# Graph attention layer followed by shared and top-two routed expert feed-forward

A Trainium2 kernel in raw Bass, and a series of changes to it. Each change is traced through the code, then its result is given.

Five engine streams, ordered only by counted semaphores, first process 16 row tiles of 128 tokens through layer norm, attention and routing, with float32r operands split into a high part "h" and a low part "l" so that `product` takes three passes. The tensor engine writes into eight PSUM banks, the scalar engine copies out the high parts and applies `Exp` and `Silu`, and the vector engine subtracts to obtain the low parts and does the masking and routing. Pool computes `rstd`, scatters token rows into `slots` and adds every expert tile to `acc` by an indirect accumulating DMA. The expert phase runs 16 tiles of the shared expert and then a count of routed tiles read from `table`, while rows are loaded into `e_x` ahead of use. Sync loads the weights, and at the end it waits on `e_x_in` and `added` before it copies `acc` to `out`.

## The inputs

The reference program's inputs, by name, type and shape:

~~~text
x: float32 [2048, 512]
adj: float32 [2048, 2048]
L0_gnn_W_q: float32 [512, 512]
L0_gnn_b_q: float32 [512]
L0_gnn_W_k: float32 [512, 512]
L0_gnn_b_k: float32 [512]
L0_gnn_W_v: float32 [512, 512]
L0_gnn_b_v: float32 [512]
L0_ffn_Wr: float32 [512, 8]
L0_ffn_Wg_s: float32 [512, 1024]
L0_ffn_Wu_s: float32 [512, 1024]
L0_ffn_Wd_s: float32 [1024, 512]
L0_ffn_Wg: float32 [8, 512, 1024]
L0_ffn_Wu: float32 [8, 512, 1024]
L0_ffn_Wd: float32 [8, 1024, 512]
~~~

## The kernel

This version passes the check below. Parts that the changes do not touch are left out, as marked.

~~~python
from contextlib import ExitStack
import concourse.bass as bass
from concourse import mybir
F32 = mybir.dt.float32
F32R = mybir.dt.float32r
I32 = mybir.dt.int32
U32 = mybir.dt.uint32
ALU = mybir.AluOpType
ACT = mybir.ActivationFunctionType
AX = mybir.AxisListType.X
P = 128
LN_EPS = 1e-5
MASKED = -10000.0
def gnn_moe(nc, x, adj, w_q, b_q, w_k, b_k, w_v, b_v, w_r, wg_s, wu_s, wd_s, wg, wu, wd, out):
    T, D = x.shape
    E, _, F = wg.shape
    NT = T // P
    DC = D // P
    FC = F // P
    KB = T // 512
    KG = T // 512
    SCALE = 1.0 / float(D) ** 0.5
    STAGES = E + 1
    MAX_TILES = NT + 2 * T // P + E
    SLOT_TILES = MAX_TILES + 2
    ROW = D + 2
    assert D == 512 and F == 1024 and E == 8 and NT == 16
    acc = nc.dram_tensor("acc", [T + P, D], F32, kind="Internal").ap()
    tokens = nc.dram_tensor("tokens", [T, ROW], F32, kind="Internal").ap()
    slots = nc.dram_tensor("slots", [(SLOT_TILES - NT) * P, ROW], F32, kind="Internal").ap()
    with ExitStack() as ctx:
        BASE = 16512
        def at(name, offset, shape, dtype=F32):
            return nc.alloc_sbuf_tensor_at(name, shape, dtype, offset=BASE + offset)
        K = 1024
        ctx.enter_context(nc.sbuf_tensor("arena", [P, 207 * K], mybir.dt.uint8))
        xnT = {"h": at("xnT_h", 0, [P, DC, T], F32R), "l": at("xnT_l", 32 * K, [P, DC, T], F32R)}
        v = {"h": at("v_h", 64 * K, [P, NT, D], F32R), "l": at("v_l", 96 * K, [P, NT, D], F32R)}
        A = {"h": at("A_h", 128 * K, [P, DC, D], F32R), "l": at("A_l", 136 * K, [P, DC, D], F32R)}
# ... lines 40 to 75 left out
        def keep(name, shape, dtype=F32):
            n = 4
            for k in shape[1:]:
                n *= k
            t = at(name, small[0], shape, dtype)
            small[0] += -(-n // 32) * 32
            assert small[0] <= 207 * K
            return t
# ... lines 84 to 136 left out
        bank = [ctx.enter_context(nc.psum_tensor(f"bank{n}", [P, 512], F32)) for n in range(8)]
        sems = {}
        def sem(name):
            if name not in sems:
                sems[name] = ctx.enter_context(nc.semaphore(name))
            return sems[name]
        def wait(eng, name, value):
            if isinstance(value, int) and value <= 0:
                return
            eng.wait_ge(sem(name), value)
        def wait_apart(eng, name, value):
            wait(eng, name, value)
            if not isinstance(value, int):
                eng.sem_inc(sem(f"waits_{eng.engine.name}"), 1)
        def rows(a, t):
            return a[bass.ds(t * P, P), :]
        PASSES = (("h", "h"), ("h", "l"), ("l", "h"))
        def product(pe, o, lhs, rhs, chunks, first=True, last=True):
            n = 0
            for c in chunks:
                for a, b in PASSES:
                    n += 1
                    mm = pe.matmul(o, lhs(a, c), rhs(b, c), start=first and n == 1,
                                   stop=last and n == 3 * len(chunks))
            return mm
        block = ctx.enter_context(nc.Block())
        SPLIT_GU = 2 * DC
        SPLIT_DN = 4
        UNPLACED = 2
        EARLY = 12
        def queries_follow(j, b, nxt):
            return nxt and b == 0 and (not isinstance(j, int) or j + 1 < NT // 2)
        @block.sync
        def _(sp):
            sp.dma_start(bqk[:, 0, :], b_q.rearrange("(p c) -> p c", c=DC)).then_inc(sem("in_b"), 16)
            sp.dma_start(bqk[:, 1, :], b_k.rearrange("(p c) -> p c", c=DC)).then_inc(sem("in_b"), 16)
            sp.dma_start(wk_raw[:], w_k.rearrange("(p c) n -> p c n", c=DC)).then_inc(sem("in_wk"), 16)
            sp.dma_start(wq_raw[:], w_q.rearrange("(p c) n -> p c n", c=DC)).then_inc(sem("in_wq"), 16)
            sp.dma_start(wv_raw[:], w_v.rearrange("(c p) n -> p c n", p=P)).then_inc(sem("in_wv"), 16)
            sp.dma_start(bv_row[:], b_v.rearrange("(a n) -> a n", a=1).broadcast_to([P, D])).then_inc(sem("in_bv"), 16)
            sp.dma_start(w_r_sb[:], w_r.rearrange("(c p) e -> p c e", p=P)).then_inc(sem("in_wr"), 16)
            def load_x(t, b):
                sp.dma_start(x_t[:, b, :], rows(x, t)).then_inc(sem(f"x_in{b}"), 16)
            load_x(0, 0)
            load_x(1, 1)
# ... lines 182 to 186 left out
            wait(sp, "wv_turned", DC)
            sp.dma_start(adj_t[:], rows(adj, 0)).then_inc(sem("adj_in"), 16)
            def attention_step(i, b, after):
                if not isinstance(i, int) or i < NT - 1:
                    wait(sp, "scored", 4 * i + 4)
                    sp.dma_start(adj_t[:], rows(adj, i + 1)).then_inc(sem("adj_in"), 16)
                if not isinstance(i, int) or i < NT:
                    wait(sp, "x1_done", i - 1)
                    sp.dma_start(x_t[:, b, :], rows(x, i)).then_inc(sem(f"xr_in{b}"), 16)
                if after:
                    wait(sp, "x1_done", i)
                    sp.dma_start(rows(acc, i - 1), x1[:]).then_inc(sem("x1_out"), 16)
                    wait(sp, "x2_done", i)
                    wait(sp, "x2meta", i)
                    sp.dma_start(rows(tokens, i - 1), x2row[:]).then_inc(sem("x2_out"), 16)
            attention_step(0, 0, False)
            attention_step(1, 1, True)
# ... lines 204 to 209 left out
            for m, w in enumerate((wg_s, wu_s)):
                sp.dma_start(gu_raw[0][m][:], w.rearrange("(c p) f -> p c f", p=P)).then_inc(sem("gu_in"), 16)
            attention_step(NT, 0, True)
            wait(sp, "ranked", NT)
            wait(sp, "x1_out", 16 * NT)
            wait(sp, "x2_out", 16 * NT)
            sp.wait_ge(sem("pad_out"), 16 * (SLOT_TILES - NT + 1))
            sp.dma_start(dn_raw[:], wd_s.rearrange("(c p) d -> p c d", p=P)).then_inc(sem("dn_in"), 16)
            sp.dma_start(e_x[:], rows(tokens, 0)).then_inc(sem("e_x_in"), 16)
            def load_send(t, k):
                sp.dma_start(send[:, k, :], rows(tokens, t)).then_inc(sem(f"send_in{k}"), 16)
            for k in range(4):
                load_send(k // 2, k)
            with sp.Fori(1, NT // 2) as j:
                for k in range(4):
                    sp.wait_ge(sem(f"sent{k}"), j * 16)
                    load_send(2 * j + k // 2, k)
            for k in range(4):
                sp.wait_ge(sem(f"sent{k}"), NT // 2 * 16)
            wait(sp, "table", 1)
            def load_gate_up(e, s):
                for m, w in enumerate((wg, wu)):
                    sp.dma_start(gu_raw[s][m][:], w[bass.ds(e, 1), :, :].rearrange("e (c p) f -> p (e c) f", p=P)).then_inc(sem("gu_in"), 16)
            def load_down(e):
                wait(sp, "dn_l", SPLIT_DN * (e + 1))
                sp.dma_start(dn_raw[:], wd[bass.ds(e, 1), :, :].rearrange("e (c p) d -> p (e c) d", p=P)).then_inc(sem("dn_in"), 16)
            load_gate_up(0, 1)
            load_down(0)
            wait(sp, "up_done", NT)
            load_gate_up(1, 0)
            load_down(1)
            with sp.Fori(1, E // 2) as j:
                for s in range(2):
                    e = 2 * j + s
                    end = sp.value_load(table[0:1, bass.ds(e, 1)], min_val=NT, max_val=MAX_TILES)
                    wait(sp, "up_done", end)
                    load_gate_up(e, 1 - s)
                    load_down(e)
            n_tiles = sp.value_load(table[0:1, E + 1:E + 2], min_val=NT, max_val=MAX_TILES)
            wait(sp, "e_x_in", n_tiles * 16 + 32)
            wait(sp, "added", n_tiles * 16)
            half = T // 2
            sp.dma_start(out[0:half, :], acc[0:half, :]).then_inc(sem("out"), 16)
            sp.dma_start(out[half:T, :], acc[half:T, :]).then_inc(sem("out"), 16)
            sp.wait_ge(sem("out"), 32)
        @block.gpsimd
        def _(pool):
            pool.memset(ident[:], 0.0).then_inc(sem("pz"), 1)
            pool.memset(before[:], 1.0).then_inc(sem("pz"), 1)
            pool.memset(ones[:], 1.0).then_inc(sem("consts"), 1)
            pool.memset(neg_half[:], -0.5).then_inc(sem("consts"), 1)
            pool.memset(base[:], 0.0).then_inc(sem("consts"), 1)
            pool.iota(iota8[:], pattern=[[1, E]], base=0, channel_multiplier=0,
                      allow_small_or_imprecise_dtypes=True).then_inc(sem("consts"), 1)
            pool.iota(tok[:], pattern=[[P, NT]], base=0, channel_multiplier=1).then_inc(sem("tok"), 1)
            pool.wait_ge(sem("pz"), 2)
            pool.affine_select(out=ident[:], in_=ident[:], compare_op=ALU.not_equal, fill=1.0, base=0,
                               pattern=[[-1, P]], channel_multiplier=1).then_inc(sem("consts"), 1)
            pool.affine_select(out=before[:], in_=before[:], compare_op=ALU.is_gt, fill=0.0, base=0,
                               pattern=[[1, P]], channel_multiplier=-1).then_inc(sem("consts"), 1)
            pool.memset(padrow[:, 0:D + 1], 0.0).then_inc(sem("pad"), 1)
            pool.iota(padrow[:, D + 1:ROW].bitcast(I32), pattern=[[0, 1]], base=T, channel_multiplier=1).then_inc(sem("pad"), 1)
            def power(n):
                wait(pool, "var", n)
                pool.tensor_tensor(rstd[:], var_e[:], neg_half[:], ALU.pow).then_inc(sem("rstd"), 1)
# ... lines 275 to 277 left out
                    power(t + 1)
                    pool.wait_ge(sem("xT1_l"), t + 1)
                    pool.tensor_copy(xnT["l"][:, :, bass.ds(t * P, P)],
                                     xT1["l"][:, b, :, :].bitcast(F32)).then_inc(sem("xnT_l"), 1)
            pool.wait_ge(sem("pad"), 2)
            pool.dma_start(acc[T:T + P, :], padrow[:, 0:D]).then_inc(sem("pad_out"), 16)
            with pool.Fori(0, SLOT_TILES - NT) as t:
                pool.dma_start(rows(slots, t), padrow[:]).then_inc(sem("pad_out"), 16)
            pool.wait_ge(sem("tok"), 1)
            with pool.Fori(0, NT) as t:
                wait_apart(pool, "x2_out", t * 16)
                pool.memset(x2row[:, D:D + 1], 1.0).then_inc(sem("x2meta0"), 1)
                pool.wait_ge(sem("x2meta0"), t + 1)
                pool.tensor_copy(x2row[:, D + 1:ROW].bitcast(I32), tok[:, bass.ds(t, 1)]).then_inc(sem("x2meta"), 1)
                power(NT + t + 1)
            def add(g):
                wait_apart(pool, "y_done", g + 1)
                pool.indirect_dma_start(acc, bass.IndirectOffsetOnAxis(ap=meta[:, 1:2].bitcast(I32), axis=0),
                                        y[:], None, compute_op=ALU.add).then_inc(sem("added"), 16)
                pool.wait_ge(sem("added"), g * 16 + 16)
            pool.wait_ge(sem("pad_out"), 16 * (SLOT_TILES - NT + 1))
            with pool.Fori(0, UNPLACED) as g:
                add(g)
            pool.wait_ge(sem("table"), 1)
            with pool.Fori(0, NT // 2) as j:
                add(j + UNPLACED)
                for k in range(4):
                    n = 4 * j + k
                    t = 2 * j + k // 2
                    pool.wait_ge(sem(f"send_in{k}"), j * 16 + 16)
                    pool.tensor_copy(send[:, k, D:D + 1], routes[:, bass.ds(t, 1), 2 * E + 2 + k % 2]).then_inc(sem("addressed"), 1)
                    pool.tensor_copy(idx[:, k:k + 1], pos_i[:, k % 2, bass.ds(t, 1)]).then_inc(sem("addressed"), 1)
                    wait_apart(pool, "addressed", 2 * n + 2)
                    pool.indirect_dma_start(slots, bass.IndirectOffsetOnAxis(ap=idx[:, k:k + 1], axis=0),
                                            send[:, k, :], None).then_inc(sem(f"sent{k}"), 16)
            n_tiles = pool.value_load(table[0:1, E + 1:E + 2], min_val=NT, max_val=MAX_TILES)
            with pool.Fori(NT // 2 + UNPLACED, n_tiles) as g:
                add(g)
        @block.tensor
        def _(pe):
            pe.wait_ge(sem("consts"), 6)
            pe.wait_ge(sem("in_wv"), 16)
            for c in range(DC):
                for o in range(DC):
# ... lines 322 to 339 left out
            pe.wait_ge(sem("c2_done"), 2)
            def before_attention(t, b, this, prev):
                if this:
                    wait(pe, "ln1_done", t + 1)
                    wait(pe, "xT1_l", t - 1)
                    for c in range(DC):
                        mm = pe.transpose(bank[b][:, c * P:(c + 1) * P], xn[:, b, c * P:(c + 1) * P], ident[:])
                    mm.then_inc(sem("xn_turned"), 1)
                if prev:
                    wait(pe, "xT1_l", t)
                    wait(pe, "v_f_done", t - 2)
                    product(pe, bank[3 - b][:], lambda a, c: xT1[a][:, 1 - b, c, :],
                            lambda b_, c: wvT[b_][:, c, :], range(DC)).then_inc(sem("v_ps"), 1)
                    wait(pe, "sq_done", t - 2)
                    for n in range(2 * DC):
                        mm = pe.matmul(bank[5 - b][:, 0:2], xT1["hl"[n // DC]][:, 1 - b, n % DC, :],
                                       c2[:, n % DC, :], start=n == 0, stop=n == 2 * DC - 1)
                    mm.then_inc(sem("sq_ps"), 1)
            before_attention(0, 0, True, False)
            before_attention(1, 1, True, True)
            with pe.Fori(1, NT // 2) as j:
                before_attention(2 * j, 0, True, True)
                before_attention(2 * j + 1, 1, True, True)
            before_attention(NT, 0, False, True)
            def queries(j, half):
                for c in range(2):
                    m = 2 * half + c
                    mm = product(pe, bank[7][:, c * 256:(c + 1) * 256], lambda a, d: A[a][:, d, m * P:(m + 1) * P],
                                 lambda b, d: xnT[b][:, d, bass.ds(j * 256, 256)], range(DC))
                mm.then_inc(sem("y_ps"), 1)
            def scores(i, b, n):
                wait(pe, "scored", 4 * (i - 1) + n + 1)
                product(pe, bank[n][:], lambda a, c: yT[a][:, c, b * P:(b + 1) * P],
                        lambda b_, c: xnT[b_][:, c, n * 512:(n + 1) * 512], range(DC)).then_inc(sem("scores"), 1)
            def turn(i, b, g):
                wait(pe, "exp_done", i + 1)
                wait(pe, "pT_l", 4 * i + g - 1)
                for c in range(4):
                    k = 4 * g + c
                    mm = pe.transpose(bank[4 + g % 2][:, c * P:(c + 1) * P], sc[:, b, k * P:(k + 1) * P], ident[:])
                mm.then_inc(sem("p_turned"), 1)
            def attend(i, g):
                wait(pe, "pT_l", 4 * i + g + 1)
                if g == 0:
                    wait(pe, "relu_done", i)
                product(pe, bank[6][:], lambda a, c: pT[a][:, g % 2, c * P:(c + 1) * P],
                        lambda b, c: v[b][:, 4 * g + c, :], range(4), first=g == 0, last=g == 3
                        ).then_inc(sem("attended"), 1)
            def attention_step(j, b, this=True, nxt=True, prev=True):
                i = 2 * j + b
                if nxt:
# ... lines 391 to 428 left out
                if prev:
# ... lines 430 to 433 left out
                    pe.matmul(bank[7][:, 0:E], before[:], both[:], start=True, stop=True)
                    pe.matmul(bank[7][:, E:2 * E], ones[:], both[:], start=True, stop=True).then_inc(sem("counted"), 1)
            pe.wait_ge(sem("xnT_h"), NT)
            pe.wait_ge(sem("xnT_l"), NT)
# ... lines 438 to 453 left out
            def turn_rows(g):
                wait(pe, "e_x_in", g * 16 + 16)
                wait(pe, "e_xT_l", g)
                for c in range(DC):
                    mm = pe.transpose(bank[7][:, c * P:(c + 1) * P], e_x[:, c * P:(c + 1) * P], ident[:])
                mm.then_inc(sem("x_turned"), 1)
            def expert_tile(g, s):
                def project(m, f, read):
                    wait(pe, read, g)
                    n = 2 * f + m
                    return product(pe, bank[n][:], lambda a, c: e_xT[a][:, c, :],
                                   lambda b, c: (gu_h if b == "h" else gu_l)[s][m][:, c, f * 512:(f + 1) * 512], range(DC))
                def turn_hidden(f):
                    wait(pe, f"hid{f}", g + 1)
                    wait(pe, f"hT_l{f}", g)
                    for c in range(4):
                        mm = pe.transpose(bank[4 + f][:, c * P:(c + 1) * P], hid[:, f, c * P:(c + 1) * P], ident[:])
                    mm.then_inc(sem(f"h_turned{f}"), 1)
                def down(chunks):
                    return product(pe, bank[6][:], lambda a, c: hT[a][:, c, :],
                                   lambda b, c: (dn_h if b == "h" else dn_l)[:, c, :], chunks,
                                   first=chunks[0] == 0, last=chunks[-1] == FC - 1)
                wait(pe, "e_xT_l", g + 1)
                project(0, 0, "silu0").then_inc(sem("gate0"), 1)
                project(1, 0, "hid0").then_inc(sem("up0"), 1)
                project(0, 1, "silu1").then_inc(sem("gate1"), 1)
                turn_hidden(0)
                project(1, 1, "hid1").then_inc(sem("up_done"), 1)
                wait(pe, "hT_l0", g + 1)
                wait(pe, "y_done", g)
                down(range(0, 2))
                turn_hidden(1)
                down(range(2, 4))
                turn_rows(g + 1)
                wait(pe, "hT_l1", g + 1)
                down(range(4, FC)).then_inc(sem("down_done"), 1)
            turn_rows(0)
            pe.wait_ge(sem("gu_l"), SPLIT_GU)
            pe.wait_ge(sem("dn_l"), SPLIT_DN)
            with pe.Fori(0, NT) as g:
                expert_tile(g, 0)
            pe.wait_ge(sem("table"), 1)
            with pe.Fori(0, E // 2) as j:
                for k in range(2):
                    e = 2 * j + k
                    first = pe.value_load(table[0:1, bass.ds(e + 1, 1)], min_val=NT, max_val=MAX_TILES)
                    end = pe.value_load(table[0:1, bass.ds(e + 2, 1)], min_val=NT, max_val=MAX_TILES)
                    wait_apart(pe, "gu_l", e * SPLIT_GU + 2 * SPLIT_GU)
                    wait_apart(pe, "dn_l", e * SPLIT_DN + 2 * SPLIT_DN)
                    with pe.Fori(first, end) as g:
                        expert_tile(g, 1 - k)
        @block.scalar
        def _(act):
            def copy(o, i, scale=None):
                return act.activation(o, i, ACT.Copy) if scale is None else act.activation(o, i, ACT.Copy, scale=scale)
            act.wait_ge(sem("in_wk"), 16)
            copy(wk["h"][:], wk_raw[:]).then_inc(sem("wqk_h"), 1)
            act.wait_ge(sem("in_wq"), 16)
# ... lines 512 to 519 left out
            act.wait_ge(sem("wqk_l"), 2)
            def before_attention(t, b, this, prev):
                if this:
                    wait(act, "xn_turned", t + 1)
                    wait(act, "sq_ps", t - 1)
                    wait(act, "xnT_h", t - 1)
                    wait(act, "xT1_l", t - 1)
                    copy(xT1["h"][:, b, :, :], bank[b][:].rearrange("p (c q) -> p c q", c=DC)).then_inc(sem("xT1_h"), 1)
                    wait(act, "xT1_h", t + 1)
                    copy(xnT["h"][:, :, bass.ds(t * P, P)], xT1["h"][:, b, :, :].bitcast(F32)).then_inc(sem("xnT_h"), 1)
                if prev:
                    wait(act, "v_f_done", t)
                    copy(v["h"][:, bass.ds(t - 1, 1), :], v_f[:, 1 - b:2 - b, :]).then_inc(sem("v_h"), 1)
            before_attention(0, 0, True, False)
            before_attention(1, 1, True, True)
            with act.Fori(1, NT // 2) as j:
                before_attention(2 * j, 0, True, True)
                before_attention(2 * j + 1, 1, True, True)
            before_attention(NT, 0, False, True)
            def queries(n, half):
                wait(act, "yT_f", n + 1)
                copy(yT["h"][:, 2 * half:2 * half + 2, :], y_f[:]).then_inc(sem("yT_h"), 1)
            def probabilities(i, b):
                wait(act, "nmx_done", i + 1)
                act.activation(sc[:, b, :], sc[:, b, :], ACT.Exp, bias=nmx[:, b:b + 1],
                               accum_out=den[:, b:b + 1]).then_inc(sem("exp_done"), 1)
            def group(i, g):
                n = 4 * i + g
                wait(act, "p_turned", n + 1)
                wait(act, "attended", n - 1)
                wait(act, "pT_l", n - 1)
                copy(pT["h"][:, g % 2, :], bank[4 + g % 2][:]).then_inc(sem("pT_h"), 1)
            def attention_step(j, b, this=True, nxt=True, prev=True):
                i = 2 * j + b
                if prev:
# ... lines 555 to 593 left out
            def split_gate_up(stage, s):
                wait(act, "gu_in", stage * 32 + 32)
                for m in range(2):
                    for c in range(DC):
                        copy(gu_h[s][m][:, c, :], gu_raw[s][m][:, c, :]).then_inc(sem("gu_h"), 1)
            def split_down(stage, first):
                wait(act, "dn_in", stage * 16 + 16)
                wait(act, "down_done", first)
                for c in range(SPLIT_DN):
                    k = FC // SPLIT_DN
                    copy(dn_h[:, c * k:(c + 1) * k, :], dn_raw[:, c * k:(c + 1) * k, :]).then_inc(sem("dn_h"), 1)
            def turned_rows(g):
                wait(act, "x_turned", g + 1)
                wait(act, "up_done", g)
                wait(act, "e_xT_l", g)
                copy(e_xT["h"][:], bank[7][:].rearrange("p (c q) -> p c q", c=DC)).then_inc(sem("e_xT_h"), 1)
            def expert_tile(g, source, row):
                for f in range(2):
                    wait(act, f"gate{f}", g + 1)
                    wait(act, f"hid{f}", g)
                    act.activation(sil[:, f, :], bank[2 * f][:], ACT.Silu).then_inc(sem(f"silu{f}"), 1)
                for f in range(2):
                    wait(act, f"h_turned{f}", g + 1)
                    wait(act, "down_done", g)
                    wait(act, f"hT_l{f}", g)
                    copy(hT["h"][:, 4 * f:4 * f + 4, :], bank[4 + f][:].rearrange("p (c q) -> p c q", c=4)
                         ).then_inc(sem(f"hT_h{f}"), 1)
                turned_rows(g + 1)
                wait(act, "meta_next", g + 2)
                act.dma_start(e_x[:], rows(source, row)).then_inc(sem("e_x_in"), 16)
                wait(act, "down_done", g + 1)
                wait(act, "meta", g + 1)
                wait(act, "added", g * 16)
                copy(y[:], bank[6][:], scale=meta[:, 0:1]).then_inc(sem("y_done"), 1)
            split_gate_up(0, 0)
            split_down(0, 0)
            turned_rows(0)
            wait(act, "meta_next", 1)
            act.dma_start(e_x[:], rows(tokens, 1)).then_inc(sem("e_x_in"), 16)
            with act.Fori(0, EARLY) as g:
                expert_tile(g, tokens, g + 2)
            split_gate_up(1, 1)
            with act.Fori(EARLY, NT - 2) as g:
                expert_tile(g, tokens, g + 2)
            for k in range(4):
                act.wait_ge(sem(f"sent{k}"), NT // 2 * 16)
            expert_tile(NT - 2, slots, 0)
            expert_tile(NT - 1, slots, 1)
            act.wait_ge(sem("table"), 1)
            with act.Fori(0, E // 2) as j:
                for k in range(2):
                    e = 2 * j + k
                    first = act.value_load(table[0:1, bass.ds(e + 1, 1)], min_val=NT, max_val=MAX_TILES)
                    end = act.value_load(table[0:1, bass.ds(e + 2, 1)], min_val=NT, max_val=MAX_TILES)
                    when = act.value_load(table[0:1, bass.ds(e + 16, 1)], min_val=0, max_val=MAX_TILES)
                    split_down(e + 1, first)
                    with act.Fori(first, end) as g:
                        expert_tile(g, slots, g + 2 - NT)
                        with act.If(g == when):
                            split_gate_up(e + 2, k)
        @block.vector
        def _(dve):
            def minus(o, a, b):
                return dve.tensor_tensor(o, a, b.bitcast(F32), ALU.subtract)
            dve.wait_ge(sem("consts"), 6)
            dve.wait_ge(sem("in_b"), 32)
            for c in range(DC):
                dve.tensor_scalar(bk_rep[:, c, :], ones[:], bqk[:, 1, c:c + 1], None, ALU.mult).then_inc(sem("bk_rep"), 1)
            for n, (w, raw) in enumerate(((wk, wk_raw), (wq, wq_raw))):
                dve.wait_ge(sem("wqk_h"), n + 1)
# ... lines 664 to 672 left out
            dve.wait_ge(sem("c1_done"), 2 * DC + 1)
            dve.tensor_copy(c2[:, :, 0], c2_raw[:]).then_inc(sem("c2_done"), 1)
            dve.wait_ge(sem("c2_done"), 1)
            minus(c2[:, :, 1], c2_raw[:], c2[:, :, 0]).then_inc(sem("c2_done"), 1)
            for c in range(DC):
                dve.wait_ge(sem("A_h"), c + 1)
                minus(A["l"][:, c, :], bank[c][:], A["h"][:, c, :]).then_inc(sem("A_done"), 1)
            def statistics(a, n):
                dve.bn_stats(stat[:], a).then_inc(sem("stat"), 1)
                wait_apart(dve, "stat", n)
                dve.bn_aggr(mv[:], stat[:]).then_inc(sem("mean_var"), 1)
                dve.wait_ge(sem("mean_var"), n)
                dve.tensor_scalar(var_e[:], mv[:, 1:2], LN_EPS, None, ALU.add).then_inc(sem("var"), 1)
                dve.wait_ge(sem("rstd"), n)
            dve.wait_ge(sem("in_bv"), 16)
            def before_attention(t, b, this, prev, j):
                if this:
                    dve.wait_ge(sem(f"x_in{b}"), j * 16 + 16)
                    wait(dve, "xn_turned", t - 1)
                    statistics(x_t[:, b, :], t + 1)
                    dve.tensor_scalar(xn[:, b, :], x_t[:, b, :], mv[:, 0:1], rstd[:, 0:1], ALU.subtract,
                                      ALU.mult).then_inc(sem("ln1_done"), 1)
                    wait(dve, "xT1_h", t + 1)
                    wait(dve, "xnT_l", t - 1)
                    wait(dve, "sq_ps", t - 1)
                    minus(xT1["l"][:, b, :, :], bank[b][:].rearrange("p (c q) -> p c q", c=DC),
                          xT1["h"][:, b, :, :]).then_inc(sem("xT1_l"), 1)
                if prev:
                    wait(dve, "v_ps", t)
                    wait(dve, "v_h", t - 2)
                    wait(dve, "v_l", t - 2)
                    dve.tensor_tensor(v_f[:, 1 - b, :], bank[3 - b][:], bv_row[:], ALU.add).then_inc(sem("v_f_done"), 1)
                    wait(dve, "sq_ps", t)
                    wait(dve, "sq_done", t - 1)
                    dve.tensor_reduce(tsum[:], bank[5 - b][:, 0:2], AX, ALU.add).then_inc(sem("sq_sum"), 1)
                    wait(dve, "sq_sum", t)
                    dve.tensor_scalar(s_q[:, bass.ds(t - 1, 1)], tsum[:], bb[:, 0:1], SCALE, ALU.add,
                                      ALU.mult).then_inc(sem("sq_done"), 1)
                    wait(dve, "v_h", t)
                    minus(v["l"][:, bass.ds(t - 1, 1), :], v_f[:, 1 - b:2 - b, :],
                          v["h"][:, bass.ds(t - 1, 1), :]).then_inc(sem("v_l"), 1)
            before_attention(0, 0, True, False, 0)
            before_attention(1, 1, True, True, 0)
            with dve.Fori(1, NT // 2) as j:
                before_attention(2 * j, 0, True, True, j)
                before_attention(2 * j + 1, 1, True, True, j)
            before_attention(NT, 0, False, True, NT // 2)
            def queries(n, half):
                wait(dve, "y_ps", n + 1)
                wait(dve, "yT_h", n)
                wait(dve, "yT_l", n)
                for c in range(2):
                    m = 2 * half + c
                    ins = dve.tensor_scalar(y_f[:, c, :], bank[7][:, c * 256:(c + 1) * 256], c1[:, m:m + 1], SCALE,
                                            ALU.add, ALU.mult)
                ins.then_inc(sem("yT_f"), 1)
                wait(dve, "yT_h", n + 1)
                minus(yT["l"][:, 2 * half:2 * half + 2, :], y_f[:], yT["h"][:, 2 * half:2 * half + 2, :]).then_inc(sem("yT_l"), 1)
            def mask(i, b, n):
                wait(dve, "scores", 4 * i + n + 1)
                if n == 0:
                    wait(dve, "adj_in", i * 16 + 16)
                    wait(dve, "p_turned", 4 * (i - 1))
                dve.scalar_tensor_tensor(out=sc[:, b, n * 512:(n + 1) * 512], in0=bank[n][:], scalar=s_q[:, bass.ds(i, 1)],
                                         in1=adj_t[:, n * 512:(n + 1) * 512], op0=ALU.add, op1=ALU.mult
                                         ).then_inc(sem("scored"), 1)
            def fill_zeros(i, b, n):
                part = sc[:, b, n * 512:(n + 1) * 512]
                wait(dve, "scored", 4 * i + n + 1)
                wait(dve, "filled", 4 * i + n)
                dve.tensor_scalar(fill[:], part, 0.0, MASKED, ALU.is_equal, ALU.mult).then_inc(sem("zeros"), 1)
                if n == 0:
                    wait(dve, "nmx_done", i)
                wait_apart(dve, "zeros", 4 * i + n + 1)
                dve.tensor_tensor_reduce(out=part, in0=part, in1=fill[:], scale=1.0, scalar=-3.0e38, op0=ALU.add,
                                         op1=ALU.max, accum_out=mx4[:, n:n + 1]).then_inc(sem("filled"), 1)
            def row_max(i, b):
                wait(dve, "filled", 4 * i + 4)
                wait(dve, "exp_done", i - 1)
                dve.tensor_reduce(nmx[:, b:b + 1], mx4[:], AX, ALU.max, negate=True).then_inc(sem("nmx_done"), 1)
            def group(i, g):
                n = 4 * i + g
                wait(dve, "pT_h", n + 1)
                minus(pT["l"][:, g % 2, :], bank[4 + g % 2][:], pT["h"][:, g % 2, :]).then_inc(sem("pT_l"), 1)
            ROUTER = 15
            def attention_step(j, b, this=True, nxt=True, prev=True):
                i = 2 * j + b
                if prev:
# ... lines 761 to 767 left out
                    statistics(x1[:], NT + i)
                    wait(dve, "x2_out", 16 * (i - 1))
                    wait(dve, "x2_turned", i - 1)
                    dve.tensor_scalar(x2row[:, 0:D], x1[:], mv[:, 0:1], rstd[:, 0:1], ALU.subtract,
# ... lines 772 to 783 left out
                if prev:
                    wait(dve, "logits", i)
                    dve.tensor_copy(lg[:], bank[7][:, 0:E]).then_inc(sem("logits_read"), 1)
                    wait(dve, "logits_read", i)
                    dve.tensor_reduce(nlm[:], lg[:], AX, ALU.max, negate=True).then_inc(sem("nlm_done"), 1)
                if nxt:
                    mask(i + 1, 1 - b, 3)
                    fill_zeros(i + 1, 1 - b, 3)
                ahead = queries_follow(j, b, nxt)
                if ahead:
                    queries(2 * j + 2, 0)
                at_start = (i - 1) * ROUTER
                steps = [0]
                def then(ins):
                    steps[0] += 1
                    ins.then_inc(sem("routing"), 1)
                    wait_apart(dve, "routing", at_start + steps[0])
                if prev:
                    wait(dve, "lex_done", i)
                    then(dve.reciprocal(lrs[:], lsum[:]))
                    then(dve.tensor_scalar(rw[:], lex[:], lrs[:, 0:1], None, ALU.mult))
                    then(dve.max(top[:], rw[:]))
                    then(dve.max_index(topi[:], top[:], rw[:]))
                    dve.tensor_tensor(tdiff[:], top[:, 1:2], top[:, 0:1], ALU.subtract).then_inc(sem("tdiff_done"), 1)
                    then(dve.tensor_copy(topf[:], topi[:, 0:2]))
                    for k in range(2):
                        then(dve.tensor_scalar(route[:, k * E:(k + 1) * E], iota8[:], topf[:, k:k + 1], None, ALU.is_equal))
                    dve.tensor_tensor(both[:], route[:, 0:E], route[:, E:2 * E], ALU.add).then_inc(sem("picked"), 1)
                if this:
# ... lines 813 to 849 left out
            def split_gate_up(stage, s):
                for m in range(2):
                    for c in range(DC):
                        wait(dve, "gu_h", stage * SPLIT_GU + m * DC + c + 1)
                        minus(gu_l[s][m][:, c, :], gu_raw[s][m][:, c, :], gu_h[s][m][:, c, :]).then_inc(sem("gu_l"), 1)
            def split_down(stage):
                for c in range(SPLIT_DN):
                    k = FC // SPLIT_DN
                    wait(dve, "dn_h", stage * SPLIT_DN + c + 1)
                    minus(dn_l[:, c * k:(c + 1) * k, :], dn_raw[:, c * k:(c + 1) * k, :],
                          dn_h[:, c * k:(c + 1) * k, :]).then_inc(sem("dn_l"), 1)
            def turned_rows(g):
                wait(dve, "e_x_in", g * 16 + 16)
                wait(dve, "meta", g)
                dve.tensor_copy(meta_next[:].bitcast(I32), e_x[:, D:ROW].bitcast(I32)).then_inc(sem("meta_next"), 1)
                wait(dve, "e_xT_h", g + 1)
                minus(e_xT["l"][:], bank[7][:].rearrange("p (c q) -> p c q", c=DC), e_xT["h"][:]).then_inc(sem("e_xT_l"), 1)
            def expert_tile(g):
                for f in range(2):
                    wait(dve, f"silu{f}", g + 1)
                    wait(dve, "up0" if f == 0 else "up_done", g + 1)
                    wait(dve, f"h_turned{f}", g)
                    dve.tensor_tensor(hid[:, f, :], bank[2 * f + 1][:], sil[:, f, :], ALU.mult).then_inc(sem(f"hid{f}"), 1)
                    if f == 0:
                        wait(dve, "added", g * 16)
                        wait(dve, "y_done", g)
                        wait(dve, "meta_next", g + 1)
                        dve.tensor_copy(meta[:].bitcast(I32), meta_next[:].bitcast(I32)).then_inc(sem("meta"), 1)
                    if f == 0:
                        hidden(g, 0)
                hidden(g, 1)
                turned_rows(g + 1)
            def hidden(g, f):
                wait(dve, f"hT_h{f}", g + 1)
                minus(hT["l"][:, 4 * f:4 * f + 4, :], bank[4 + f][:].rearrange("p (c q) -> p c q", c=4),
                      hT["h"][:, 4 * f:4 * f + 4, :]).then_inc(sem(f"hT_l{f}"), 1)
            chain = [0]
            def then(ins):
                chain[0] += 1
                ins.then_inc(sem("placing"), 1)
                dve.wait_ge(sem("placing"), chain[0])
            def place_picks():
                then(dve.tensor_scalar(tiles_f[:], base[:], float(P - 1), None, ALU.add))
                then(dve.tensor_copy(cnt_i[:], tiles_f[:]))
                then(dve.tensor_scalar(tiles_i[:], cnt_i[:], P.bit_length() - 1, None, ALU.arith_shift_right))
                then(dve.tensor_scalar(tiles_f[:], tiles_i[:], 1.0, None, ALU.max))
                then(dve.memset(bnd[:, 0:1], 0.0))
                then(dve.memset(bnd[:, 1:2], float(NT)))
                for e in range(E):
                    then(dve.tensor_tensor(bnd[:, e + 2:e + 3], bnd[:, e + 1:e + 2], tiles_f[:, e:e + 1], ALU.add))
                then(dve.tensor_scalar(cut[:, 0, :], bnd[:, 0:E + 1], 1.0, None, ALU.add))
                then(dve.tensor_scalar(cut[:, 1, :], bnd[:, 1:E + 2], -1.0, None, ALU.add))
                then(dve.tensor_tensor(cut[:, 0, :], cut[:, 0, :], cut[:, 1, :], ALU.min))
                then(dve.memset(cut[:, 0, E:E + 1], 0.0))
                then(dve.tensor_copy(table[:, 0:E + 2], bnd[:]))
                then(dve.tensor_copy(table[:, 16:16 + E], cut[:, 0, 1:E + 1]))
                then(dve.tensor_scalar(off[:], bnd[:, 1:E + 1], float(P), -float(P * NT), ALU.mult, ALU.add))
                for k in range(2):
                    for e in range(E):
                        then(dve.tensor_scalar(place[:, :, e], routes[:, :, k * E + e], off[:, e:e + 1], None, ALU.mult))
                    then(dve.tensor_reduce(where[:], place[:], AX, ALU.add))
                    then(dve.tensor_tensor(wherek[:], where[:], routes[:, :, 2 * E + k], ALU.add))
                    then(dve.tensor_copy(pos_i[:, k, :], wherek[:]))
                dve.tensor_copy(bnd[:, 0:1], bnd[:, 0:1]).then_inc(sem("table"), 1)
            split_gate_up(0, 0)
            split_down(0)
            turned_rows(0)
            with dve.Fori(0, UNPLACED) as g:
                expert_tile(g)
            place_picks()
            with dve.Fori(UNPLACED, EARLY) as g:
                expert_tile(g)
            split_gate_up(1, 1)
            with dve.Fori(EARLY, NT) as g:
                expert_tile(g)
            with dve.Fori(0, E // 2) as j:
                for k in range(2):
                    e = 2 * j + k
                    first = dve.value_load(table[0:1, bass.ds(e + 1, 1)], min_val=NT, max_val=MAX_TILES)
                    end = dve.value_load(table[0:1, bass.ds(e + 2, 1)], min_val=NT, max_val=MAX_TILES)
# ... lines 930 to 935 left out
_INS = ['x', 'adj', 'L0_gnn_W_q', 'L0_gnn_b_q', 'L0_gnn_W_k', 'L0_gnn_b_k', 'L0_gnn_W_v', 'L0_gnn_b_v',
        'L0_ffn_Wr', 'L0_ffn_Wg_s', 'L0_ffn_Wu_s', 'L0_ffn_Wd_s', 'L0_ffn_Wg', 'L0_ffn_Wu', 'L0_ffn_Wd']
_OUTS = [((2048, 512), 'float32')]
def kernel(**inputs):
# ... lines 940 to 945 left out
    for name in _INS:
        a = _np.ascontiguousarray(inputs[name])
        arrays[f"in_{name}_dram"] = a
        args.append(nc.dram_tensor(f"in_{name}_dram", a.shape, _mybir.dt.from_np(a.dtype), kind="ExternalInput").ap())
    for i, (shape, dtype) in enumerate(_OUTS):
        dt = _mybir.dt.from_np(_np.dtype(dtype))
        args.append(nc.dram_tensor(f"out_{i}_dram", shape, dt, kind="ExternalOutput").ap())
# ... lines 953 to 957 left out
~~~

## The check

Each version is built for the chip and then run in the instruction-level simulator with its race detector on. The run must end, and the outputs must be finite and agree with the reference within bounds. A version can fail by a data race (a PSUM bank conflict among them), a semaphore race, a deadlock, NaN or inf, wrong values, a read of memory that it has not written, or a refusal by the build. The simulator fills memory that was never written with NaN and refuses most reads of bytes that still belong to an earlier tile.

## Change 1, to the kernel above

~~~diff
--- before.py
+++ after.py
@@ -144,10 +144,6 @@
             if isinstance(value, int) and value <= 0:
                 return
             eng.wait_ge(sem(name), value)
-        def wait_apart(eng, name, value):
-            wait(eng, name, value)
-            if not isinstance(value, int):
-                eng.sem_inc(sem(f"waits_{eng.engine.name}"), 1)
         def rows(a, t):
             return a[bass.ds(t * P, P), :]
         PASSES = (("h", "h"), ("h", "l"), ("l", "h"))
@@ -246,7 +242,6 @@
                     load_gate_up(e, 1 - s)
                     load_down(e)
             n_tiles = sp.value_load(table[0:1, E + 1:E + 2], min_val=NT, max_val=MAX_TILES)
-            wait(sp, "e_x_in", n_tiles * 16 + 32)
             wait(sp, "added", n_tiles * 16)
             half = T // 2
             sp.dma_start(out[0:half, :], acc[0:half, :]).then_inc(sem("out"), 16)
@@ -285,13 +280,13 @@
                 pool.dma_start(rows(slots, t), padrow[:]).then_inc(sem("pad_out"), 16)
             pool.wait_ge(sem("tok"), 1)
             with pool.Fori(0, NT) as t:
-                wait_apart(pool, "x2_out", t * 16)
+                wait(pool, "x2_out", t * 16)
                 pool.memset(x2row[:, D:D + 1], 1.0).then_inc(sem("x2meta0"), 1)
                 pool.wait_ge(sem("x2meta0"), t + 1)
                 pool.tensor_copy(x2row[:, D + 1:ROW].bitcast(I32), tok[:, bass.ds(t, 1)]).then_inc(sem("x2meta"), 1)
                 power(NT + t + 1)
             def add(g):
-                wait_apart(pool, "y_done", g + 1)
+                pool.wait_ge(sem("y_done"), g + 1)
                 pool.indirect_dma_start(acc, bass.IndirectOffsetOnAxis(ap=meta[:, 1:2].bitcast(I32), axis=0),
                                         y[:], None, compute_op=ALU.add).then_inc(sem("added"), 16)
                 pool.wait_ge(sem("added"), g * 16 + 16)
@@ -307,7 +302,7 @@
                     pool.wait_ge(sem(f"send_in{k}"), j * 16 + 16)
                     pool.tensor_copy(send[:, k, D:D + 1], routes[:, bass.ds(t, 1), 2 * E + 2 + k % 2]).then_inc(sem("addressed"), 1)
                     pool.tensor_copy(idx[:, k:k + 1], pos_i[:, k % 2, bass.ds(t, 1)]).then_inc(sem("addressed"), 1)
-                    wait_apart(pool, "addressed", 2 * n + 2)
+                    pool.wait_ge(sem("addressed"), 2 * n + 2)
                     pool.indirect_dma_start(slots, bass.IndirectOffsetOnAxis(ap=idx[:, k:k + 1], axis=0),
                                             send[:, k, :], None).then_inc(sem(f"sent{k}"), 16)
             n_tiles = pool.value_load(table[0:1, E + 1:E + 2], min_val=NT, max_val=MAX_TILES)
@@ -498,8 +493,8 @@
                     e = 2 * j + k
                     first = pe.value_load(table[0:1, bass.ds(e + 1, 1)], min_val=NT, max_val=MAX_TILES)
                     end = pe.value_load(table[0:1, bass.ds(e + 2, 1)], min_val=NT, max_val=MAX_TILES)
-                    wait_apart(pe, "gu_l", e * SPLIT_GU + 2 * SPLIT_GU)
-                    wait_apart(pe, "dn_l", e * SPLIT_DN + 2 * SPLIT_DN)
+                    pe.wait_ge(sem("gu_l"), e * SPLIT_GU + 2 * SPLIT_GU)
+                    pe.wait_ge(sem("dn_l"), e * SPLIT_DN + 2 * SPLIT_DN)
                     with pe.Fori(first, end) as g:
                         expert_tile(g, 1 - k)
         @block.scalar
@@ -679,7 +674,7 @@
                 minus(A["l"][:, c, :], bank[c][:], A["h"][:, c, :]).then_inc(sem("A_done"), 1)
             def statistics(a, n):
                 dve.bn_stats(stat[:], a).then_inc(sem("stat"), 1)
-                wait_apart(dve, "stat", n)
+                dve.wait_ge(sem("stat"), n)
                 dve.bn_aggr(mv[:], stat[:]).then_inc(sem("mean_var"), 1)
                 dve.wait_ge(sem("mean_var"), n)
                 dve.tensor_scalar(var_e[:], mv[:, 1:2], LN_EPS, None, ALU.add).then_inc(sem("var"), 1)
@@ -741,9 +736,9 @@
                 wait(dve, "scored", 4 * i + n + 1)
                 wait(dve, "filled", 4 * i + n)
                 dve.tensor_scalar(fill[:], part, 0.0, MASKED, ALU.is_equal, ALU.mult).then_inc(sem("zeros"), 1)
+                wait(dve, "zeros", 4 * i + n + 1)
                 if n == 0:
                     wait(dve, "nmx_done", i)
-                wait_apart(dve, "zeros", 4 * i + n + 1)
                 dve.tensor_tensor_reduce(out=part, in0=part, in1=fill[:], scale=1.0, scalar=-3.0e38, op0=ALU.add,
                                          op1=ALU.max, accum_out=mx4[:, n:n + 1]).then_inc(sem("filled"), 1)
             def row_max(i, b):
@@ -797,7 +792,7 @@
                 def then(ins):
                     steps[0] += 1
                     ins.then_inc(sem("routing"), 1)
-                    wait_apart(dve, "routing", at_start + steps[0])
+                    dve.wait_ge(sem("routing"), at_start + steps[0])
                 if prev:
                     wait(dve, "lex_done", i)
                     then(dve.reciprocal(lrs[:], lsum[:]))
~~~

The change deletes wait_apart and its sem_inc, uses plain waits in its place, moves the zeros wait ahead of the nmx_done wait in fill_zeros, and drops sync's final wait on e_x_in. Two things are to be checked: whether every load into e_x is known to have landed when the kernel ends, and whether each instruction behind the replaced waits is still held by all of them.

Sync loads tile 0 into `e_x`, scalar loads tile 1, and each `expert_tile(g, ...)` on scalar loads tile g + 2. With n_tiles tiles that makes n_tiles + 2 loads, so `e_x_in` ends at n_tiles * 16 + 32. `turn_rows(g + 1)` and `turned_rows(g + 1)` at g = n_tiles - 1 wait for n_tiles * 16 + 16, one load short. Sync's `wait(sp, "added", n_tiles * 16)` follows `y_done`, which scalar raises after it has issued that load; issuing is not landing. The Trainium skill (DMA: Bandwidth & Descriptors) makes the full semaphore count the proof that a DMA has landed. The last 16 increments are ordered before nothing.

Each replaced wait remains a `wait_ge` ahead of the same instruction, and the deleted `sem_inc` held nothing back. In `fill_zeros` the `zeros` and `nmx_done` waits both still precede `tensor_tensor_reduce`. This place holds.

That last tile is never turned, so `out` would be right on a chip; the broken rule is an increment still open when the program ends.

Verdict: it fails with a semaphore race.

Result: the version failed with a semaphore race.

~~~text
SemaphoreRace: The program ends on core 0 but no engine of the core is ordered after these semaphore increments. Wait for each on core 0 before the program ends (a plain Pool drain also waits for Pool's own DMAs):
  semaphore $124 e_x_in: Activation (I-3166) (incremented it to 864)
~~~

## Change 2, to the kernel above

~~~diff
--- before.py
+++ after.py
@@ -284,12 +284,14 @@
             with pool.Fori(0, SLOT_TILES - NT) as t:
                 pool.dma_start(rows(slots, t), padrow[:]).then_inc(sem("pad_out"), 16)
             pool.wait_ge(sem("tok"), 1)
-            with pool.Fori(0, NT) as t:
-                wait_apart(pool, "x2_out", t * 16)
-                pool.memset(x2row[:, D:D + 1], 1.0).then_inc(sem("x2meta0"), 1)
-                pool.wait_ge(sem("x2meta0"), t + 1)
+            pool.memset(x2row[:, D:D + 1], 1.0).then_inc(sem("x2_weight"), 1)
+            def label(t):
+                wait(pool, "x2_out", t * 16)
                 pool.tensor_copy(x2row[:, D + 1:ROW].bitcast(I32), tok[:, bass.ds(t, 1)]).then_inc(sem("x2meta"), 1)
                 power(NT + t + 1)
+            label(0)
+            with pool.Fori(1, NT) as t:
+                label(t)
             def add(g):
                 wait_apart(pool, "y_done", g + 1)
                 pool.indirect_dma_start(acc, bass.IndirectOffsetOnAxis(ap=meta[:, 1:2].bitcast(I32), axis=0),
~~~

The change sets column D of x2row to 1.0 once before the loop instead of once per tile, drops the x2meta0 wait, and peels the first tile as label(0). Two things are to be checked: whether the single memset of x2row is ordered before every DMA that sync issues from x2row, and whether column D keeps 1.0 through all NT tiles.

The `memset` of `x2row[:, D:D + 1]` stands in Pool's stream ahead of `label(0)`, whose `tensor_copy` raises `x2meta` to 1. Sync stores from `x2row` behind `wait(sp, "x2meta", i)`, first with i = 1. The Trainium skill (GPSIMD Engine Reference) says that a Q7 core starts an instruction once its share of the one before is finished, and that completion needs all eight cores. Both instructions use the same partitions, so `x2meta` at 1 stands behind the memset on every core, and later stores wait for larger counts.

D is 512 and ROW is 514. Vector writes `x2row[:, 0:D]`, columns 0 to 511; the `tensor_copy` writes `x2row[:, D + 1:ROW]`, column 513; the memset writes column 512. The stores only read, so 1.0 stays.

The dropped `x2meta0` wait separated writes to different columns. `label(0)` omits only a wait for 0, later calls keep `x2_out` at t * 16, and 1 + 15 calls bring `x2meta` to 16.

Verdict: it passes the check.

Result: the version passed the check.

## Change 3, to the kernel above

~~~diff
--- before.py
+++ after.py
@@ -144,10 +144,6 @@
             if isinstance(value, int) and value <= 0:
                 return
             eng.wait_ge(sem(name), value)
-        def wait_apart(eng, name, value):
-            wait(eng, name, value)
-            if not isinstance(value, int):
-                eng.sem_inc(sem(f"waits_{eng.engine.name}"), 1)
         def rows(a, t):
             return a[bass.ds(t * P, P), :]
         PASSES = (("h", "h"), ("h", "l"), ("l", "h"))
@@ -285,13 +281,13 @@
                 pool.dma_start(rows(slots, t), padrow[:]).then_inc(sem("pad_out"), 16)
             pool.wait_ge(sem("tok"), 1)
             with pool.Fori(0, NT) as t:
-                wait_apart(pool, "x2_out", t * 16)
+                wait(pool, "x2_out", t * 16)
                 pool.memset(x2row[:, D:D + 1], 1.0).then_inc(sem("x2meta0"), 1)
                 pool.wait_ge(sem("x2meta0"), t + 1)
                 pool.tensor_copy(x2row[:, D + 1:ROW].bitcast(I32), tok[:, bass.ds(t, 1)]).then_inc(sem("x2meta"), 1)
                 power(NT + t + 1)
             def add(g):
-                wait_apart(pool, "y_done", g + 1)
+                pool.wait_ge(sem("y_done"), g + 1)
                 pool.indirect_dma_start(acc, bass.IndirectOffsetOnAxis(ap=meta[:, 1:2].bitcast(I32), axis=0),
                                         y[:], None, compute_op=ALU.add).then_inc(sem("added"), 16)
                 pool.wait_ge(sem("added"), g * 16 + 16)
@@ -307,7 +303,7 @@
                     pool.wait_ge(sem(f"send_in{k}"), j * 16 + 16)
                     pool.tensor_copy(send[:, k, D:D + 1], routes[:, bass.ds(t, 1), 2 * E + 2 + k % 2]).then_inc(sem("addressed"), 1)
                     pool.tensor_copy(idx[:, k:k + 1], pos_i[:, k % 2, bass.ds(t, 1)]).then_inc(sem("addressed"), 1)
-                    wait_apart(pool, "addressed", 2 * n + 2)
+                    pool.wait_ge(sem("addressed"), 2 * n + 2)
                     pool.indirect_dma_start(slots, bass.IndirectOffsetOnAxis(ap=idx[:, k:k + 1], axis=0),
                                             send[:, k, :], None).then_inc(sem(f"sent{k}"), 16)
             n_tiles = pool.value_load(table[0:1, E + 1:E + 2], min_val=NT, max_val=MAX_TILES)
@@ -498,8 +494,8 @@
                     e = 2 * j + k
                     first = pe.value_load(table[0:1, bass.ds(e + 1, 1)], min_val=NT, max_val=MAX_TILES)
                     end = pe.value_load(table[0:1, bass.ds(e + 2, 1)], min_val=NT, max_val=MAX_TILES)
-                    wait_apart(pe, "gu_l", e * SPLIT_GU + 2 * SPLIT_GU)
-                    wait_apart(pe, "dn_l", e * SPLIT_DN + 2 * SPLIT_DN)
+                    pe.wait_ge(sem("gu_l"), e * SPLIT_GU + 2 * SPLIT_GU)
+                    pe.wait_ge(sem("dn_l"), e * SPLIT_DN + 2 * SPLIT_DN)
                     with pe.Fori(first, end) as g:
                         expert_tile(g, 1 - k)
         @block.scalar
@@ -679,7 +675,7 @@
                 minus(A["l"][:, c, :], bank[c][:], A["h"][:, c, :]).then_inc(sem("A_done"), 1)
             def statistics(a, n):
                 dve.bn_stats(stat[:], a).then_inc(sem("stat"), 1)
-                wait_apart(dve, "stat", n)
+                dve.wait_ge(sem("stat"), n)
                 dve.bn_aggr(mv[:], stat[:]).then_inc(sem("mean_var"), 1)
                 dve.wait_ge(sem("mean_var"), n)
                 dve.tensor_scalar(var_e[:], mv[:, 1:2], LN_EPS, None, ALU.add).then_inc(sem("var"), 1)
@@ -741,9 +737,9 @@
                 wait(dve, "scored", 4 * i + n + 1)
                 wait(dve, "filled", 4 * i + n)
                 dve.tensor_scalar(fill[:], part, 0.0, MASKED, ALU.is_equal, ALU.mult).then_inc(sem("zeros"), 1)
+                wait(dve, "zeros", 4 * i + n + 1)
                 if n == 0:
                     wait(dve, "nmx_done", i)
-                wait_apart(dve, "zeros", 4 * i + n + 1)
                 dve.tensor_tensor_reduce(out=part, in0=part, in1=fill[:], scale=1.0, scalar=-3.0e38, op0=ALU.add,
                                          op1=ALU.max, accum_out=mx4[:, n:n + 1]).then_inc(sem("filled"), 1)
             def row_max(i, b):
@@ -797,7 +793,7 @@
                 def then(ins):
                     steps[0] += 1
                     ins.then_inc(sem("routing"), 1)
-                    wait_apart(dve, "routing", at_start + steps[0])
+                    dve.wait_ge(sem("routing"), at_start + steps[0])
                 if prev:
                     wait(dve, "lex_done", i)
                     then(dve.reciprocal(lrs[:], lsum[:]))
~~~

The change deletes wait_apart with its sem_inc, puts plain waits in its place on three engines, and moves the zeros wait ahead of the nmx_done wait in fill_zeros. Two things are to be checked: whether each instruction behind consecutive register-valued waits is still held by all of them, and whether tensor_tensor_reduce starts only when fill is written and mx4 has been read.

`wait_apart` issued a wait and, for a register value, a `sem_inc`. The increment holds no instruction back; the wait does. Every replaced line keeps its wait, with the same semaphore and value, in the same engine's stream, for example `y_done` before the accumulating DMA, `addressed` before the scatter, `gu_l` and `dn_l` before the tensor loop, `stat` before `bn_aggr`. Neighbouring register waits are already a form that this kernel uses: `v_ps`, `v_h` and `v_l` stand directly together before one `tensor_tensor` in the vector loop. An instruction behind such a row is reached only when all have passed.

`tensor_tensor_reduce` reads `fill` and writes one column of `mx4`. `zeros` rises once per `fill_zeros`, so 4 * i + n + 1 includes the `tensor_scalar` just in front. `row_max` reads `mx4` and raises `nmx_done` once per tile, so i means that tiles 0 to i - 1 have been read. Both waits still stand before the reduce with no instruction between them, so their order is immaterial. For n = 1 to 3 the `filled` wait puts the reduce behind the one at n = 0.

Verdict: it passes the check.

Result: the version passed the check.

## Change 4, to the kernel above

~~~diff
--- before.py
+++ after.py
@@ -357,7 +357,9 @@
                     mm.then_inc(sem("sq_ps"), 1)
             before_attention(0, 0, True, False)
             before_attention(1, 1, True, True)
-            with pe.Fori(1, NT // 2) as j:
+            before_attention(2, 0, True, True)
+            before_attention(3, 1, True, True)
+            with pe.Fori(2, NT // 2) as j:
                 before_attention(2 * j, 0, True, True)
                 before_attention(2 * j + 1, 1, True, True)
             before_attention(NT, 0, False, True)
@@ -532,7 +534,9 @@
                     copy(v["h"][:, bass.ds(t - 1, 1), :], v_f[:, 1 - b:2 - b, :]).then_inc(sem("v_h"), 1)
             before_attention(0, 0, True, False)
             before_attention(1, 1, True, True)
-            with act.Fori(1, NT // 2) as j:
+            before_attention(2, 0, True, True)
+            before_attention(3, 1, True, True)
+            with act.Fori(2, NT // 2) as j:
                 before_attention(2 * j, 0, True, True)
                 before_attention(2 * j + 1, 1, True, True)
             before_attention(NT, 0, False, True)
~~~

The change peels tiles 2 and 3 of before_attention out of the tensor and scalar loops, which now start at 2, and leaves the vector loop as it is. Two things are to be checked: whether the peeled calls wait for the same semaphore values as the loop's first iteration did, and whether xn_turned, xT1_h and v_h still reach the counts that the vector engine expects.

`before_attention(2, 0, True, True)` on the tensor engine waits for `ln1_done` 3, then `xT1_l` 1 and 2; on scalar it waits for `xn_turned` 3, `sq_ps`, `xnT_h` and `xT1_l` 1, `xT1_h` 3 and `v_f_done` 2. With j = 1 the loop formed the same values from t = 2 * j. Two waits differ in form: `v_f_done` and `sq_done` at t - 2 = 0 are omitted for a constant, and a wait for at least 0 passes at once in a register. At t = 3 both become waits for 1 and are issued. The buffer index b is 0 and 1, the parity of the tile, as it was in the loop.

The loops now run j = 2 to 7, which is 12 tiles. Four straight calls before them make 16 tiles, so `xn_turned` and `xT1_h` each reach 16. The calls with `prev` set run t = 1 to 16, so `v_h` reaches 16 as well. Vector's largest waits are `xT1_h` at t + 1 = 16 and `v_h` at t = 16. The instructions come in the same order on both engines, so every count is met as before it was needed.

Verdict: it passes the check.

Result: the version passed the check.

## Change 5, to the kernel above

~~~diff
--- before.py
+++ after.py
@@ -490,7 +490,8 @@
             turn_rows(0)
             pe.wait_ge(sem("gu_l"), SPLIT_GU)
             pe.wait_ge(sem("dn_l"), SPLIT_DN)
-            with pe.Fori(0, NT) as g:
+            expert_tile(0, 0)
+            with pe.Fori(1, NT) as g:
                 expert_tile(g, 0)
             pe.wait_ge(sem("table"), 1)
             with pe.Fori(0, E // 2) as j:
~~~

The change peels the first shared-expert tile out of the tensor engine's loop as expert_tile(0, 0) and starts the loop at 1. Two things are to be checked: whether the waits that wait() omits for constant values of 0 guard nothing in the first tile, and whether e_x_in, e_xT_l and the other counted semaphores line up between the peeled tile and g = 1.

In `expert_tile(0, 0)` the constant 0 goes to the `silu0`, `hid0`, `silu1` and `hid1` waits of `project`, to `hT_l0` and `hT_l1` in `turn_hidden`, and to `y_done` before `down`. `wait` returns without issuing them. They protect banks 0 to 6 from being rewritten before the preceding expert tile was read out, and tile 0 has no preceding expert tile. As register values in the loop they asked for at least 0, which passes at once, so nothing that held an instruction is gone.

The positive waits are constants with the same values: `e_xT_l` 1, `hid0` and `hid1` 1, `hT_l0` and `hT_l1` 1. `turn_rows(1)` waits for `e_x_in` 32 and `e_xT_l` 1. The tile raises `gate0`, `up0`, `gate1`, `up_done` and `down_done` to 1 each. At g = 1 the loop waits for `silu0` 1, `e_xT_l` 2 and, in `turn_rows(2)`, `e_x_in` 48.

One tile plus 15 trips raise `up_done` to 16, the NT that sync waits for, and the routed loop starts at g = 16.

Verdict: it passes the check.

Result: the version passed the check.

## Change 6, to the kernel above

~~~diff
--- before.py
+++ after.py
@@ -713,7 +713,9 @@
                           v["h"][:, bass.ds(t - 1, 1), :]).then_inc(sem("v_l"), 1)
             before_attention(0, 0, True, False, 0)
             before_attention(1, 1, True, True, 0)
-            with dve.Fori(1, NT // 2) as j:
+            before_attention(2, 0, True, True, 1)
+            before_attention(3, 1, True, True, 1)
+            with dve.Fori(2, NT // 2) as j:
                 before_attention(2 * j, 0, True, True, j)
                 before_attention(2 * j + 1, 1, True, True, j)
             before_attention(NT, 0, False, True, NT // 2)
~~~

The change peels tiles 2 and 3 of before_attention out of the vector engine's loop, which now starts at 2, so their waits take constants. Two things are to be checked: whether the peeled calls, with j passed as 1, wait for the right counts of x_in0 and x_in1, and whether statistics orders bn_stats before bn_aggr where wait_apart gets an integer and issues no sem_inc.

`before_attention(2, 0, True, True, 1)` waits for `x_in0` at 1 * 16 + 16 = 32, and `before_attention(3, 1, True, True, 1)` waits for `x_in1` at 32. The loop at j = 1 used the same two expressions for the same two tiles, and at j = 2 it goes on with 48. The other waits keep their values too, for example `xT1_h` 3 and `v_ps` 2 at t = 2. `v_h` and `v_l` at t - 2 = 0 are omitted; as registers they passed at once. Four calls plus 12 in the loop keep `ln1_done` and `xT1_l` at 16.

`statistics` gets n = 3 and n = 4. `wait_apart` first calls `wait`, which issues `wait_ge` on `stat` for any positive integer; only the `sem_inc` depends on a register value. `bn_stats` raises `stat` once per call, so `stat` at 3 or 4 includes the `bn_stats` just issued, and `bn_aggr` stands behind that wait. The omitted `sem_inc` holds nothing back. Tiles 0 and 1 already take this integer path with n = 1 and 2, so both places hold.

Verdict: it passes the check.

Result: the version passed the check.
